# A change to a kernel

A Trainium2 kernel in raw Bass. Each change is traced through the code before it is run; then its result is given, and at the end why.

## The inputs

From the reference program:

~~~python
kernel_name = 'mk_gnn_preln_d4_gnn_r32_6e41b1'
~~~

The reference program's inputs, by name, type and shape:

~~~text
x: float32 [3125, 64]
src: int32 [103125]
dst: int32 [103125]
edge_attr_64: float32 [103125, 64]
edge_weight: float32 [103125]
edge_weight_n2: float32 [103125]
L0_gnn_W: float32 [64, 64]
L0_gnn_b: float32 [64]
L0_gnn_eps: float32 []
L1_gnn_W: float32 [64, 64]
L1_gnn_b: float32 [64]
L2_gnn_W: float32 [64, 64]
L2_gnn_b: float32 [64]
L2_gnn_deg_coeff: float32 [2]
L2_gnn_coeff_param: float32 [3]
L2_gnn_scale_param: float32 [1]
L3_gnn_W1: float32 [64, 128]
L3_gnn_b1: float32 [128]
L3_gnn_W2: float32 [128, 64]
L3_gnn_b2: float32 [64]
L3_gnn_bn_gamma: float32 [64]
L3_gnn_bn_beta: float32 [64]
~~~

## The kernel

This version passes the check below. Parts that the changes do not touch are left out, as marked.

~~~python
import numpy as np
import concourse.bass as bass
from concourse import mybir
from contextlib import ExitStack
N = 3125
E = 103125
D = 64
P = 128
HID = 128
NB = -(-N // P)
NP_ = NB * P
GROUP = 8 * P
SPAN = 64
NG = -(-E // GROUP)
NT = -(-E // P)
TPP = 7
WIN = 8
A = 8
BW = -(-N // A)
NPAIR = -(-N // (WIN * 4 * 2))
NWIN = NPAIR * 8
ROWS = A * BW
ROW_BUFS = 4
# ... lines 24 to 26 left out
NTP = NT + BATCH + (NT + BATCH) % 2
CHANNELS = 3
# ... lines 29 to 32 left out
RING = 5
COUNT_BUFS = 10
MOST = 2048
def gnn(nc, x_in, src_g, dst_g, src_t, dst_t, dst_n, ew_t, ew2_t, edge_attr,
        w0T, b0, eps0, w1T, b1, w2, b2, deg_coeff, coeff_param, scale_param,
        w3a, b3a, w3b, b3b, bn_gamma, bn_beta, out):
    f32, bf16, f16, i32 = mybir.dt.float32, mybir.dt.bfloat16, mybir.dt.float16, mybir.dt.int32
    ALU, ACT, AX = mybir.AluOpType, mybir.ActivationFunctionType, mybir.AxisListType
    ds = bass.ds
    ctx = ExitStack()
    with ctx:
# ... lines 44 to 51 left out
        count = nc.dram_tensor("count", [NP_, NP_], f16)
# ... lines 53 to 68 left out
        ident = sb("ident", [P, P])
# ... lines 70 to 83 left out
        xc = sb("xc", [P, NB, D])
# ... lines 85 to 88 left out
        deg_rows = sb("deg_rows", [NB, P])
        inv_row = sb("inv_row", [NB, P])
        idx = sb("idx", [P, ROW_BUFS, 8], i32)
        pass_room = sb("pass_room", [P, ROW_BUFS * 8 * D + 2 * 8 * 2 * D + 2 * 8 * SPAN])
        in_window = sb("in_window", [P, 4, BATCH, WIN], f16)
        lhs_words, rhs_words = (4 * BATCH * n // 2 for n in (CHANNELS * A * WIN, BW + 1))
        visit_room = sb("visit_room", [P, lhs_words + rhs_words])
        stage = sb("stage", [P, 4, BW])
        deg_parts = sb("deg_parts", [D, NWIN])
        deg_sel = sb("deg_sel", [D, WIN])
        deg_out = sb("deg_out", [NWIN // 4, 4, WIN])
# ... lines 100 to 104 left out
        many = sb("many", [NB, P])
        many_blocks = sb("many_blocks", [NB, 1])
        gather_i = sb("gather_i", [1, 1], i32)
# ... lines 108 to 113 left out
        coef = sb("coef", [P, 24])
        zero_h = sb("zero_h", [P, P], f16)
        zeros = sb("zeros", [P, BW + 1])
        arena = sb("arena", [P, max(NP_ + 4 * RING * BW, NTP * CHANNELS * A // 2, 8 * NP_ // 2)])
        rows_words, msg_words = ROW_BUFS * 8 * D, 2 * 8 * 2 * D
        rows_in = pass_room[:, 0:rows_words].rearrange("p (s n) -> p s n", s=ROW_BUFS)
        msg_ea = pass_room[:, rows_words:rows_words + msg_words].rearrange("p (s t n) -> p s t n", s=2, t=8)
        onehot = pass_room[:, rows_words + msg_words:rows_words + msg_words + 8 * SPAN]
        window_lhs = visit_room[:, 0:lhs_words].bitcast(f16).rearrange("p (k t n) -> p k t n", k=4, t=BATCH)
        window_rhs = visit_room[:, lhs_words:].bitcast(f16).rearrange("p (k t n) -> p k t n", k=4, t=BATCH)
        def prep(n, dt=f32):
            v = arena[:, n * TPP * P:(n + 1) * TPP * P]
            return v if dt == f32 else v.bitcast(dt)
        edge_values = arena[:, 0:NTP * CHANNELS * A // 2].bitcast(f16).rearrange("p (c a t) -> p c a t", c=CHANNELS, a=A)
        acc_flat = acc[:, :]
        x_flat, h_flat, xc_flat = (t[:, :, :].rearrange("p b d -> p (b d)") for t in (x, h, xc))
        inv_bc = arena[:, 0:NP_]
# ... lines 131 to 139 stand in the diff
        hT = hT_all[0:D, :]
        unit_hi = hT_all[:, 0:NP_ // 2].bitcast(f16)
        unit_lo = hT_all[:, NP_ // 2:NP_].bitcast(f16)
        unit_hi_lo = arena[:, 2 * RING * BW + NP_:2 * RING * BW + NP_ + NP_ // 2].bitcast(f16)
        stage_count = stage[:, :, :].bitcast(f16)[0:D, :, 0:BW]
        hidden = rows_in[:, 0:2, :]
        win_ps = pb("win_ps", [P, 2, 512])
        agg_ps = pb("agg_ps", [P, 2, 512])
        misc = pb("misc", [P, 4, 512])
# ... lines 149 to 154 stand in the diff
                 "iota_made bounds_ok ranges_ok ident_ok rhs_ones zero_ok prep_sp_z prep_sp "
                 "tables_ok var_ready std_ready h_ready table_st tr_ready tr_taken z_ready mm_ready "
                 "idx_ready idx_copied msg_ready oh_ready agg_done pass_done "
                 "in_window_ok visit_ready visit_done win_done staged deg_parts_ok "
                 "deg_mm deg_copied deg_st deg_ld rdeg_ok "
                 "wh_ready norm2_ready norm_ready inv_ready inv_tr inv_copied inv_st inv_ld "
                 "cos_ready pn_ready sub_done clamp_ready tb_ready gain_ready prop_done prop_taken "
                 "prop_tr hid_ready hid_act out_ready out_act bn_var bn_std bn_done bn_tr "
                 "pool_ranges most_ready most_mm one_ready one_mm h_scaled "
                 "x_ready out_st dve_seq act_seq gp_seq count_pad many_ok many_mm gather_ok acc_cleared "
# ... lines 165 to 173 left out
        count_ld = [sem(f"count_ld{i}") for i in range(COUNT_BUFS)]
        base_ld = [sem(f"base_ld{i}") for i in range(RING)]
        block = ctx.enter_context(nc.Block())
        HALF = [NG - NG // 2, NG // 2]
# ... lines 178 to 182 left out
        def masked(eng, value, mask):
            low = nc.s_assert_within(value & mask, 0, mask, skip_runtime_bounds_check_because="it is masked")
            return eng.snap(low)
        def load_ranges(eng, regs, it, groups):
            eng.reg_load(regs[0:10 * groups], ranges[0:1, ds(it * 10, 10 * groups)])
# ... lines 188 to 190 left out
        def window_ranges(engine, k, link):
            lo_bc, hi_bc = prep(6)[0:NG, 0:NT], prep(7)[0:NG, 0:NT]
            lo_cand, end_cand = window_slots(k)
            row = window_row[:, 2 * k:2 * k + 2]
            link(engine.tensor_scalar(row[:, 0:1], row_of[:, :], 4.0 * WIN, float(k * WIN), ALU.mult, ALU.add))
# ... lines 196 to 216 left out
        def load_choice(eng):
            eng.wait_ge(s["gather_ok"], 1)
            return eng.value_load(gather_i[0:1, 0:1], min_val=0, max_val=NB * P * P)
        @block.sync
        def _(sp):
# ... lines 222 to 228 left out
            for n, a in enumerate((deg_coeff, coeff_param, scale_param, eps0)):
                at = (0, 2, 5, 6)[n]
                sp.dma_start(coef[:, at:at + a.shape[1]], a.partition_broadcast(P)).then_inc(s["coef_in"], 16)
# ... lines 232 to 235 left out
            for d, n, g in ((tile_lo_d, 6, group_lo), (tile_hi_d, 7, group_hi)):
                sp.dma_start(prep(n), d[:].rearrange("(o t) -> o t", o=1).partition_broadcast(P)).then_inc(s["bounds_ld"], 16)
                sp.dma_start(g[:, :], d[0:NG * 8].rearrange("(g t) -> g t", t=8)).then_inc(s["bounds_ld"], 16)
# ... lines 239 to 248 left out
            def load_ea(it, half, use):
                sp.wait_ge(group_done[half], use + 1)
                sp.dma_start(msg_ea[:, half, :, D:2 * D], edges_of(it).rearrange("(p t) d -> p t d", p=P)).then_inc(ea_in[half], 16)
# ... lines 252 to 261 left out
            for k in range(4):
                sp.dma_start(base_T[NWIN * WIN + k * rows:NWIN * WIN + (k + 1) * rows, :].rearrange("r (a b) -> (r a) b", a=A),
                             zeros[0:rows * A, 0:BW]).then_inc(stage_st[k], 16)
                sp.dma_start(count[NWIN * WIN + k * rows:NWIN * WIN + (k + 1) * rows, 0:ROWS].rearrange("r (a b) -> r a b", a=A),
                             zeros[0:rows * A, :].bitcast(f16)[:, 0:BW]).then_inc(stage_st[k], 16)
            sp.dma_start(count[:, ROWS:NP_].rearrange("(b p) n -> p b n", p=P),
                         bc(zeros[:, :].bitcast(f16)[:, 0:NP_ - ROWS], 1, NB)).then_inc(s["count_pad"], 16)
            sp.dma_start(deg_d[NWIN * WIN:NP_].rearrange("(o n) -> o n", o=1), zeros[0:1, 0:NP_ - NWIN * WIN]).then_inc(s["deg_st"], 16)
# ... lines 270 to 276 left out
            def store_windows(it, first, end):
                for k in range(first, end):
                    sp.wait_ge(s["staged"], it * 4 + k + 3)
                    sp.dma_start(base_T[ds(it * 32 + k * WIN, WIN), :].rearrange("d (a b) -> a d b", a=A),
                                 stage[D:P, k, :]).then_inc(stage_st[k], 16)
                    sp.dma_start(count[ds(it * 32 + k * WIN, WIN), 0:ROWS].rearrange("d (a b) -> a d b", a=A),
                                 stage_count[:, k, :]).then_inc(stage_st[k], 16)
            def feed_group(it, m, quad):
                store_windows(it, 0, 1)
                if not isinstance(it, int) or it + AHEAD + ROW_BUFS < NG:
# ... lines 287 to 291 left out
            last_quad = (NG - AHEAD - ROW_BUFS) // ROW_BUFS
            with sp.Fori(0, last_quad) as i:
# ... lines 294 to 297 left out
            for it in range(2 * NPAIR + 2, NG):
                load_ea(it, it % 2, it // 2)
            sp.wait_ge(s["deg_copied"], 1)
            sp.dma_start(deg_d[0:NWIN * WIN].rearrange("(j w d) -> w j d", j=4, d=WIN), deg_out[:, :, :]).then_inc(s["deg_st"], 16)
            sp.wait_ge(s["deg_st"], 32)
            sp.dma_start(deg_rows[:, :], deg_d[:].rearrange("(b p) -> b p", p=P)).then_inc(s["deg_ld"], 16)
            gather = load_choice(sp)
# ... lines 305 to 311 stand in the diff
            with sp.If(gather > 0):
                store_table(1)
            with sp.Else():
                count_loop(sp, lambda q, k, use: load_count(0, q, k))
                sp.sem_inc(s["table_st"], 16)
                for q in range(COUNT_BUFS // 2):
                    load_count(1, q, q)
            clamped = load_clamped(sp)
            with sp.If(clamped > 0):
                sp.wait_ge(s["inv_copied"], 1)
                sp.dma_start(inv_norm_d[:].rearrange("(b p) -> b p", p=P), inv_row[:, :]).then_inc(s["inv_st"], 16)
                sp.wait_ge(s["inv_st"], 16)
                sp.dma_start(inv_bc, inv_norm_d[:].rearrange("(o n) -> o n", o=1).partition_broadcast(P)).then_inc(s["inv_ld"], 16)
            with sp.Fori(0, A) as a:
# ... lines 326 to 332 stand in the diff
                for q in range(COUNT_BUFS // 2, COUNT_BUFS):
                    load_count(1, q, q)
                with sp.Fori(1, NB // COUNT_BUFS) as i:
                    for k in range(COUNT_BUFS):
                        load_count(1, i * COUNT_BUFS + k, k)
                for q in range(NB // COUNT_BUFS * COUNT_BUFS, NB):
                    load_count(1, q, q % COUNT_BUFS)
                sp.sem_inc(s["table_st"], 16)
# ... lines 341 to 345 left out
        def _(gp):
            acc_i = acc_flat.bitcast(i32)
            nc.gpsimd.iota(row_of_i[:, :], [[0, 1]], base=0, channel_multiplier=1).then_inc(s["iota_made"], 1)
            nc.gpsimd.iota(acc_i[:, 0:NP_], [[1, NP_]], base=0, channel_multiplier=0).then_inc(s["iota_made"], 1)
            gp.sem_inc(s["tb_ready"], RING)
            steps = [0]
            def link(ins):
                steps[0] += 1
                ins.then_inc(s["gp_seq"], 1)
                gp.wait_ge(s["gp_seq"], steps[0])
# ... lines 356 to 359 left out
            gp.sem_inc(s["pool_ranges"], 1)
# ... lines 361 to 363 left out
            def gather_rows(p, it, buf, ready, signal, **add):
                gp.wait_ge(ready, max(p - 1, 0) * NG + it + 1 if isinstance(it, int) else gp.snap(groups, min_val=0) + 1)
# ... lines 366 to 373 left out
            def gather_pass(p):
                def one(it, half, use):
                    gp.wait_ge(group_done[half], HALF[half] * p + 1 + use)
                    nc.gpsimd.tensor_copy(idx[:, half, :], src_group[:, ds(it * 8, 8)]).then_inc(s["idx_copied"], 1)
# ... lines 378 to 393 left out
            clamped = load_clamped(gp)
            with gp.If(clamped > 0):
                with gp.Fori(0, A) as a:
                    for k in range(NB):
                        gp.wait_ge(base_ld[k % RING], (a * (NB // RING) + k // RING + 1) * 16)
                        gp.wait_ge(s["clamp_ready"], a * NB + k + 1)
                        nc.gpsimd.tensor_tensor(base_in[:, k % RING, :], base_in[:, k % RING, :],
                                                clamp_t[:, k % RING, :], ALU.mult).then_inc(s["tb_ready"], 1)
# ... lines 402 to 404 left out
        def _(act):
            done = [0]
            def link(ins):
                done[0] += 1
                ins.then_inc(s["act_seq"], 1)
                act.wait_ge(s["act_seq"], done[0])
            act.sem_inc(s["staged"], 2)
# ... lines 412 to 415 left out
            for m in range(ROW_BUFS):
                nc.scalar.copy(idx[:, m, :], src_group[:, m * 8:(m + 1) * 8]).then_inc(s["idx_ready"], 1)
            std(0)
            act.wait_ge(s["prep_sp_z"], 1)
            for v in (prep(5)[:, 0:NT], coef[:, 7:8]):
                link(nc.scalar.activation(v, v, ACT.Abs))
                link(nc.scalar.activation(v, v, ACT.Exp, scale=-1.0))
                link(nc.scalar.activation(v, v, ACT.Ln, bias=1.0))
            nc.scalar.activation(coef[:, 2:5], coef[:, 2:5], ACT.Exp).then_inc(s["prep_sp"], 1)
            def take_transposed(n):
                for q in range(TR_GROUPS):
                    w = min(4, NB - 4 * q) * P
                    act.wait_ge(s["tr_ready"], n * TR_GROUPS + q + 1)
                    nc.scalar.copy(hT[:, q * 512:q * 512 + w], misc[0:D, q % 3, 0:w]).then_inc(s["tr_taken"], 1)
            take_transposed(0)
            def relu_group(m, quad, last=False):
                act.wait_ge(row_in[m], quad * P + P)
                act.wait_ge(group_done[m % 2], quad * 2 + m // 2 + 1)
                nc.scalar.activation(msg_ea[:, m % 2, :, 0:D], rows_in[:, m, :].rearrange("p (t d) -> p t d", d=D),
                                     ACT.Relu).then_inc(s["msg_ready"], 1)
                if not last:
                    nc.scalar.copy(idx[:, m, :], src_group[:, ds(quad * (8 * ROW_BUFS) + 8 * (ROW_BUFS + m), 8)]).then_inc(s["idx_ready"], 1)
            def take_windows(it, first, end):
                for k in range(first, end):
                    act.wait_ge(s["win_done"], it * 4 + k + 1)
                    nc.scalar.copy(deg_parts[:, ds(it * 4 + k, 1)], win_ps[0:D, k % 2, BW:BW + 1])
                    act.wait_ge(stage_st[k], it * 32 + 32)
                    nc.scalar.copy(stage_count[:, k, :], win_ps[0:D, k % 2, 0:BW])
                    nc.scalar.copy(stage[D:P, k, :], win_ps[D:P, k % 2, 0:BW]).then_inc(s["staged"], 1)
            def finish_group(it, m, quad):
                take_windows(it, 0, 1)
                later = isinstance(it, int) and it + AHEAD + ROW_BUFS >= NG
                relu_group((m + AHEAD) % ROW_BUFS, quad + (m + AHEAD) // ROW_BUFS, later)
                take_windows(it, 1, 4)
            for it in range(AHEAD):
                relu_group(it, 0)
            last_quad = (NG - AHEAD - ROW_BUFS) // ROW_BUFS
            with act.Fori(0, last_quad) as i:
                for m in range(ROW_BUFS):
# ... lines 455 to 464 stand in the diff
                    if layer == 0:
                        take_transposed(1)
                with act.Else():
                    if layer == 0:
                        act.sem_inc(s["tr_taken"], TR_GROUPS)
                    for j in range(0, 7, 2):
                        act.wait_ge(s["sum_done"], layer * 7 + j + 1)
                        w = sum_ps[j].shape[-1]
                        nc.scalar.copy(sums[:, j * 512:j * 512 + w], sum_ps[j]).then_inc(s["sums_ready"], 1)
# ... lines 474 to 479 left out
            clamped = load_clamped(act)
            with act.If(clamped > 0):
                take_transposed(3)
                act.wait_ge(s["inv_tr"], 1)
                nc.scalar.copy(inv_row[:, :], misc[0:NB, 3, 0:P]).then_inc(s["inv_copied"], 1)
                with act.Fori(0, A) as a:
                    for k in range(NB):
                        n = a * NB + k
                        act.wait_ge(s["cos_ready"], n + 1)
                        act.wait_ge(s["prop_done"], n + 1)
                        nc.scalar.activation(pos_t[:, k % RING, :], cos_ps[k % RING], ACT.Relu, scale=coef[:, 12:13])
                        nc.scalar.activation(neg_t[:, k % RING, :], cos_ps[k % RING], ACT.Relu, scale=coef[:, 13:14]).then_inc(s["pn_ready"], 1)
                    act.wait_ge(s["prop_done"], a * NB + NB + RING)
                    nc.scalar.copy(acc_flat[0:D, ds(a * BW, BW)], prop_ps).then_inc(s["prop_taken"], 1)
            with act.Else():
                for q in range(TR_GROUPS):
                    at, w = q * 512, min(4, NB - 4 * q) * P
# ... lines 497 to 509 stand in the diff
                w = min(4, NB - 4 * q) * P
                act.wait_ge(s["hid_ready"], q + 1)
                if q >= 2:
                    act.wait_ge(s["out_ready"], q - 1)
                nc.scalar.activation(hidden[:, q % 2, 0:w], misc[:, q % 2, 0:w], ACT.Relu, bias=b3a_c[:, :]).then_inc(s["hid_act"], 1)
                act.wait_ge(s["out_ready"], q + 1)
                nc.scalar.activation(hT[:, q * 512:q * 512 + w], misc[0:D, 2 + q % 2, 0:w], ACT.Identity, bias=col64[:, 0:1]).then_inc(s["out_act"], 1)
# ... lines 517 to 519 left out
        def _(dve):
            done = [0]
            def link(ins):
                done[0] += 1
                ins.then_inc(s["dve_seq"], 1)
                dve.wait_ge(s["dve_seq"], done[0])
# ... lines 526 to 530 left out
            v.memset(window_rhs[:, :, :, BW:BW + 1], 1.0)
            v.memset(dst_tile[:, NT:NTP], float(NOWHERE))
# ... lines 533 to 535 left out
            link(v.tensor_copy(iota_node[:, :], acc_flat.bitcast(i32)[:, 0:NP_]))
            v.tensor_copy(iota_bw[:, :], iota_node[:, 0:BW])
            v.memset(agg_ps[:, :, :], 0.0)
            link(v.tensor_scalar(ident[:, :], iota_node[:, 0:P], row_of[:, :], None, ALU.is_equal))
            v.tensor_copy(ident_h[:, :], ident[:, :])
            v.memset(acc_flat, 0.0)
            v.tensor_reduce(deg_sel[:, :], ident[0:D, 0:D].rearrange("p (a d) -> p d a", d=WIN), AX.X, ALU.add).then_inc(s["ident_ok"], 1)
            dve.wait_ge(s["dst_nat_in"], 16)
            nat = prep(0, i32).rearrange("p (t e) -> p t e", t=TPP)
            v.tensor_reduce(tile_lo[:, :], nat, AX.X, ALU.min)
            v.tensor_reduce(tile_hi[:, :], nat, AX.X, ALU.max).then_inc(s["bounds_ok"], 1)
            def layernorm_relu(n):
                link(v.tensor_reduce(stat[:, 0, :], x[:, :, :], AX.X, ALU.add))
# ... lines 549 to 555 left out
                v.scalar_tensor_tensor(h[:, :, :], xc[:, :, :], 0.0, bc(stat[:, 3, :], 2, D), ALU.max, ALU.mult).then_inc(s["h_ready"], 1)
# ... lines 557 to 575 left out
            v.tensor_copy(coef[:, 7:8], coef[:, 5:6]).then_inc(s["prep_sp_z"], 1)
# ... lines 577 to 585 left out
            v.tensor_reduce(base_most[:, 0:1], cut, AX.X, ALU.max).then_inc(s["most_ready"], 1)
# ... lines 587 to 626 left out
            dve.sem_inc(s["ranges_ok"], 1)
# ... lines 628 to 638 left out
            for a in range(A):
                last = v.tensor_scalar(edge_values[:, 0, a, 0:NT], chunk_h[:, :], float(a), None, ALU.is_equal)
            link(last)
            for c in range(2):
                link(v.tensor_tensor(edge_values[:, 1 + c, :, 0:NT], edge_values[:, 0, :, 0:NT], bc(base_parts[:, c, :], 1, A), ALU.mult))
            dve.sem_inc(s["gain_ready"], RING)
# ... lines 645 to 654 left out
            def take_agg(rows):
                total = acc_flat[0:rows, ds(dve.snap(prev, min_val=0, max_val=NP_), SPAN)]
                dve.wait_ge(s["agg_done"], aggs)
                return v.tensor_tensor(total, total, agg_ps[0:rows, 0, 0:SPAN], ALU.add)
            def onehots(it, first, end, rows):
                with dve.Fori(first, end, SPAN) as b:
                    take_agg(rows)
                    v.tensor_tensor(onehot[:, :].rearrange("p (t n) -> p t n", t=8), bc(iota_node[:, ds(b, SPAN)], 1, 8),
                                    bc(dst_group[:, ds(it * 8, 8)], 2, SPAN), ALU.is_equal).then_inc(s["oh_ready"], 1)
                    dve.reg_mov(prev, b)
                    dve.reg_add(aggs, aggs, 1)
            def window_visits(it, k, first, end):
                with dve.Fori(first, end, BATCH) as t:
                    dve.wait_ge(s["visit_done"], used[k])
                    v.tensor_tensor(in_window[:, k, :, :], bc(iota_node[:, ds(it * 32 + k * WIN, WIN)], 1, BATCH),
                                    bc(dst_tile[:, ds(t, BATCH)], 2, WIN), ALU.is_equal).then_inc(s["in_window_ok"], 1)
                    for j in range(BATCH):
                        v.tensor_scalar(window_rhs[:, k, j, 0:BW], iota_bw[:, :], src_mod[:, ds(t + j, 1)], None, ALU.is_equal)
                    dve.wait_ge(s["in_window_ok"], visit)
                    v.tensor_tensor(window_lhs[:, k, :, :].rearrange("p t (c d) -> p t c d", d=WIN),
                                    bc(edge_values[:, :, :, ds(t, BATCH)].rearrange("p c a t -> p t (c a)"), 3, WIN),
                                    bc(in_window[:, k, :, :], 2, CHANNELS * A), ALU.mult).then_inc(s["visit_ready"], 1)
                    dve.reg_add(visit, visit, 1)
                    dve.reg_mov(used[k], visit)
            def group(p, it, r, windows):
# ... lines 680 to 685 stand in the diff
                n_pairs = NPAIR if p == 0 else NG // 2
                with dve.Fori(0, n_pairs) as i:
                    r = load_ranges(dve, regs, i * 2, 2)
                    for m in range(2):
# ... lines 690 to 705 stand in the diff
            v.reciprocal(rdeg[:, :], rdeg[:, :])
            dve.wait_ge(s["mm_ready"], 1)
            node_ps = misc_flat[:, 0:NB * D].rearrange("p (b d) -> p b d", d=D)
            link(v.tensor_tensor(xc[:, :, :], node_ps, bc(b_bc[:, 0, :], 1, NB), ALU.add))
            link(v.scalar_tensor_tensor(x_flat, xc_flat, 0.0, x_flat, ALU.max, ALU.add))
            dve.wait_ge(s["table_st"], 16)
            layernorm_relu(1)
            gather = load_choice(dve)
            def source_sums(layer):
                with dve.If(gather > 0):
                    v.memset(acc_flat[0:D, :], 0.0).then_inc(s["acc_cleared"], 1)
                    dve.wait_ge(s["acc_cleared"], layer + 1)
                    edge_pass(layer + 1)
                    v.memset(sums[D:P, :], 0.0)
                    if layer == 0:
                        dve.wait_ge(s["tr_taken"], 2 * TR_GROUPS)
                        v.tensor_tensor(sums[0:D, :], acc_flat[0:D, 0:NP_], hT, ALU.add).then_inc(s["sums_ready"], 7)
                    else:
                        v.tensor_copy(sums[0:D, :], acc_flat[0:D, 0:NP_]).then_inc(s["sums_ready"], 7)
                with dve.Else():
                    v.tensor_copy(h_parts[:, :, 0:D], h[:, :, :]).then_inc(s["parts_seq"], 1)
                    dve.wait_ge(s["parts_seq"], 2 * layer + 1)
                    v.tensor_tensor(xc[:, :, :], h[:, :, :], h_parts[:, :, 0:D], ALU.subtract).then_inc(s["parts_seq"], 1)
                    dve.wait_ge(s["parts_seq"], 2 * layer + 2)
                    v.tensor_scalar(h_parts[:, :, D:P], xc[:, :, :], float(MOST), None, ALU.mult).then_inc(s["parts_ready"], 1)
# ... lines 731 to 737 stand in the diff
                        dve.wait_ge(s["sum_done"], layer * 7 + j + 1)
                        v.tensor_copy(sums[:, j * 512:(j + 1) * 512], sum_ps[j]).then_inc(s["sums_ready"], 1)
            source_sums(0)
            dve.wait_ge(s["mm_ready"], 2)
            link(v.tensor_tensor(xc[:, :, :], node_ps, bc(rdeg[:, :], 2, D), ALU.mult))
            link(v.tensor_tensor(xc[:, :, :], xc[:, :, :], bc(b_bc[:, 1, :], 1, NB), ALU.add))
# ... lines 744 to 750 left out
            v.tensor_reduce(stat[:, 0, :], xc[:, :, :], AX.X, ALU.add).then_inc(s["norm2_ready"], 1)
# ... lines 752 to 755 left out
            v.tensor_reduce(short[:, :], stat[:, 0, :], AX.X, ALU.add).then_inc(s["short_ok"], 1)
            dve.wait_ge(s["short_mm"], 1)
            v.tensor_copy(short_i[:, :], win_ps[0:1, 0, 0:1]).then_inc(s["clamp_ok"], 1)
            def clamp(a, k):
                dve.wait_ge(s["tb_ready"], a * NB + k + 1)
                v.tensor_scalar(clamp_t[:, k % RING, :], inv_bc[:, ds(a * BW, BW)], stat[:, 2, k:k + 1], 1.0 / COS_EPS,
                                ALU.mult, ALU.min).then_inc(s["clamp_ready"], 1)
            def combine(a, k):
                dve.wait_ge(s["pn_ready"], a * NB + k + 1)
                pos = pos_t[:, k % RING, :]
                v.tensor_tensor(pos, pos, neg_t[:, k % RING, :], ALU.subtract).then_inc(s["sub_done"], 1)
                dve.wait_ge(s["tb_ready"], a * NB + k + 1 + RING)
                dve.wait_ge(s["sub_done"], a * NB + k + 1)
                v.tensor_tensor(pos, pos, base_in[:, k % RING, :], ALU.mult).then_inc(s["gain_ready"], 1)
            def weigh(a, k):
                dve.wait_ge(s["pn_ready"], a * NB + k + 1)
                pos = pos_t[:, k % RING, :]
                v.scalar_tensor_tensor(pos, cos_ps[k % RING], coef[:, 17:18], pos, ALU.mult, ALU.add).then_inc(s["sub_done"], 1)
            def gain(a, k):
                dve.wait_ge(base_ld[k % RING], (a * (NB // RING) + k // RING + 1) * 16)
                dve.wait_ge(s["sub_done"], a * NB + k + 1)
                pos = pos_t[:, k % RING, :]
                v.tensor_tensor(pos, pos, base_in[:, k % RING, :], ALU.mult).then_inc(s["gain_ready"], 1)
            clamped = load_clamped(dve)
# ... lines 780 to 788 left out
            with dve.Else():
                v.tensor_scalar(stat[:, 3, :], stat[:, 2, :], UNIT, None, ALU.mult).then_inc(s["unit_ready"], 1)
                dve.wait_ge(s["unit_ready"], 1)
                for half in (unit[:, :, 0:D], unit[:, :, D:P]):
                    v.tensor_tensor(half, h[:, :, :], bc(stat[:, 3, :], 2, D), ALU.mult).then_inc(s["unit_ready"], 1)
                v.tensor_scalar(xc_flat, h_flat, coef[:, 18:19], None, ALU.mult)
                for q in range(TR_GROUPS):
# ... lines 796 to 798 left out
                    v.tensor_tensor(unit_lo[:, at:at + w], misc[:, q % 3, 0:w], unit_hi[:, at:at + w], ALU.subtract).then_inc(s["unit_done"], 1)
# ... lines 800 to 825 left out
        def _(pe):
            mm = nc.tensor.matmul
            for half in range(2):
                pe.sem_inc(group_done[half], 1)
            pe.sem_inc(s["agg_done"], 1)
            pe.sem_inc(s["visit_done"], 1)
            pe.sem_inc(s["prop_done"], RING)
            pe.wait_ge(s["ident_ok"], 1)
            def transpose_nodes(n):
                for q in range(TR_GROUPS):
                    if n * TR_GROUPS + q >= 3:
                        pe.wait_ge(s["tr_taken"], n * TR_GROUPS + max(q - 2, 0))
                    for b in range(4 * q, min(4 * q + 4, NB)):
                        last = nc.tensor.transpose(misc[0:D, q % 3, (b % 4) * P:(b % 4 + 1) * P], h[:, b, :], ident[:, :])
                    last.then_inc(s["tr_ready"], 1)
            def node_product(w):
                for b in range(NB):
                    last = mm(misc_flat[:, b * D:(b + 1) * D], lhsT=hT[:, b * P:(b + 1) * P], rhs=w[:, :], start=True, stop=True)
                last.then_inc(s["mm_ready"], 1)
# ... lines 845 to 847 left out
            nc.tensor.transpose(misc[0:1, 3, 0:P], base_most[:, 0:1], ident[:, :]).then_inc(s["most_mm"], 1)
            pe.wait_ge(s["one_ready"], 1)
            mm(misc[:, 3, P:P + 1], lhsT=ones_row[:, :], rhs=base_most[0:1, 1:2], start=True, stop=True).then_inc(s["one_mm"], 1)
            pe.wait_ge(s["weights_in"], 16 * 15)
            pe.sem_inc(s["count_used"], COUNT_BUFS)
# ... lines 853 to 858 left out
            def window_visits(it, k, first, end):
                bank = win_ps[:, k % 2, 0:BW + 1]
                zero_row = zeros[:, 0:(BW + 1) // 2].bitcast(f16)
                pe.wait_ge(s["staged"], it * 4 + k + 1)
                mm(bank, lhsT=zero_h[:, :], rhs=zero_row, start=True, stop=False)
                with pe.Fori(first, end, BATCH) as _t:
                    pe.wait_ge(s["visit_ready"], visit)
                    for j in range(BATCH):
                        rhs = window_rhs[:, k, j, :]
                        mm(bank, lhsT=window_lhs[:, k, j, 0:P], rhs=rhs, start=False, stop=False)
                        last = mm(bank[D:P], lhsT=window_lhs[:, k, j, P:P + D], rhs=rhs, start=False, stop=False)
                    last.then_inc(s["visit_done"], 1)
                    pe.reg_add(visit, visit, 1)
                mm(bank[:, 0:1], lhsT=zero_h[:, :], rhs=zero_h[:, 0:1], start=False, stop=True).then_inc(s["win_done"], 1)
            def group(p, it, half, use, r, windows):
                rows = P if p == 0 else D
                with pe.Fori(r[0], r[1], SPAN) as _b:
                    if p == 0:
                        pe.wait_ge(s["msg_ready"], it + 1)
                        pe.wait_ge(ea_in[half], use * 16 + 16)
                    else:
                        pe.wait_ge(gather_in[half], use * P + P * (HALF[half] * (p - 1) + 1))
                    pe.wait_ge(s["oh_ready"], aggs)
                    for j in range(8):
                        lhsT = msg_ea[:, half, j, :] if p == 0 else rows_in[:, half, j * D:(j + 1) * D]
                        last = mm(agg_ps[0:rows, 0, 0:SPAN], lhsT=lhsT, rhs=onehot[:, j * SPAN:(j + 1) * SPAN],
                                  start=j == 0, stop=j == 7)
                    last.then_inc(s["agg_done"], 1)
                    pe.reg_add(aggs, aggs, 1)
                mm(misc[0:1, 3, 0:1], lhsT=zero_h[:, 0:1], rhs=zero_h[:, 0:1], start=True, stop=True).then_inc(group_done[half], 1)
# ... lines 889 to 911 stand in the diff
            def source_sums(layer):
                with pe.If(gather > 0):
                    if layer == 0:
                        pe.wait_ge(s["h_ready"], 2)
                        transpose_nodes(1)
                    edge_pass(layer + 1)
                with pe.Else():
                    if layer == 0:
                        pe.sem_inc(s["tr_ready"], TR_GROUPS)
                    pe.wait_ge(s["parts_ready"], layer + 1)
                    pe.wait_ge(s["tr_taken"], (2, 4)[layer] * TR_GROUPS)
                    for j in range(7):
                        w = sum_ps[j].shape[-1]
                        mm(sum_ps[j], lhsT=zero_h[:, :], rhs=zeros[:, 0:w // 2].bitcast(f16), start=True, stop=False)
                    def product(q, k, use):
                        if layer == 0:
                            pe.wait_ge(s["diag_ok"], q + 1)
                        else:
                            pe.wait_ge(count_ld[k], count_loads(k, 1, use))
# ... lines 931 to 937 stand in the diff
                        mm(sum_ps[j][:, 0:1], lhsT=zero_h[:, :], rhs=zero_h[:, 0:1], start=False, stop=True).then_inc(s["sum_done"], 1)
                pe.wait_ge(s["sums_ready"], 7 * layer + 7)
            source_sums(0)
            for b in range(NB):
                last = mm(misc_flat[:, b * D:(b + 1) * D], lhsT=sums[:, b * P:(b + 1) * P], rhs=w1[:, :], start=True, stop=True)
            last.then_inc(s["mm_ready"], 1)
            pe.wait_ge(s["h_ready"], 3)
            transpose_nodes(2)
            pe.wait_ge(s["tr_taken"], 3 * TR_GROUPS)
# ... lines 947 to 953 stand in the diff
                mm(prop_ps, lhsT=wh[:, k, :], rhs=pos_t[:, k % RING, :], start=k == 0, stop=k == NB - 1).then_inc(s["prop_done"], 1)
            pe.sem_inc(s["prop_taken"], 1)
            clamped = load_clamped(pe)
            with pe.If(clamped > 0):
                transpose_nodes(3)
                pe.wait_ge(s["tr_taken"], 4 * TR_GROUPS)
                nc.tensor.transpose(misc[0:NB, 3, 0:P], stat[:, 2, :], ident[:, :]).then_inc(s["inv_tr"], 1)
                pe.wait_ge(s["inv_copied"], 1)
                pe.wait_ge(s["h_scaled"], 1)
                with pe.Fori(0, A) as a:
                    for step in range(NB + 3):
                        if step < NB:
# ... lines 966 to 972 stand in the diff
                    if q >= 3:
                        pe.wait_ge(s["tr_taken"], 3 * TR_GROUPS + q - 2)
                        pe.wait_ge(s["unit_done"], q - 2)
                    for b in range(4 * q, min(4 * q + 4, NB)):
                        last = nc.tensor.transpose(misc[:, q % 3, (b % 4) * P:(b % 4 + 1) * P], unit[:, b, :], ident[:, :])
# ... lines 978 to 993 stand in the diff
            source_sums(1)
            for q in range(TR_GROUPS):
                w = min(4, NB - 4 * q) * P
                if q >= 2:
                    pe.wait_ge(s["hid_act"], q - 1)
                mm(misc[:, q % 2, 0:w], lhsT=w3[:, :], rhs=sums[:, q * 512:q * 512 + w], start=True, stop=False)
                mm(misc[:, q % 2, 0:w], lhsT=w3ea[D:P, :], rhs=acc_flat[D:P, q * 512:q * 512 + w], start=False, stop=True).then_inc(s["hid_ready"], 1)
# ... lines 1001 to 1003 left out
                mm(misc[0:D, 2 + q % 2, 0:w], lhsT=w3o[:, :], rhs=hidden[:, q % 2, 0:w], start=True, stop=True).then_inc(s["out_ready"], 1)
            pe.wait_ge(s["bn_done"], 1)
            for b in range(NB):
                last = nc.tensor.transpose(misc_flat[:, b * D:(b + 1) * D], acc_flat[0:D, b * P:(b + 1) * P], ident[0:D, 0:D])
            last.then_inc(s["bn_tr"], 1)
def _by_group(a, pad=None):
    whole = (NG - 1) * GROUP
    tail = a[E - GROUP:].copy()
# ... lines 1012 to 1014 left out
    return np.ascontiguousarray(full.reshape(NG, P, 8).transpose(1, 0, 2).reshape(P, NG * 8))
# ... lines 1016 to 1054 left out
~~~

## The check

Each version is built for the chip and then run in the instruction-level simulator with its race detector on. The run must end, and the outputs must be finite and agree with the reference within bounds. A version can fail by a data race, a semaphore race, a deadlock, NaN or inf, wrong values, a read of memory that it has not written, or a refusal by the build. The simulator fills memory that was never written with NaN and refuses most reads of bytes that still belong to an earlier tile.

## Change 1, to the kernel above

~~~diff
--- before.py
+++ after.py
@@ -131,9 +131,10 @@
         rings = arena[:, NP_:NP_ + 4 * RING * BW].rearrange("p (r s w) -> p r s w", r=4, s=RING)
         base_in, pos_t, clamp_t, neg_t = (rings[:, r] for r in range(4))
         tile_words = NP_ // 2
-        count_tiles = [room[:, n * tile_words:(n + 1) * tile_words].bitcast(f16)
-                       for room, n in [(visit_room, n) for n in range(2)] + [(pass_room, n) for n in range(3)]
-                       + [(arena, n) for n in range(5)]]
+        visit_tiles, pass_tiles, arena_tiles = (
+            [room[:, n * tile_words:(n + 1) * tile_words].bitcast(f16) for n in range(tiles)]
+            for room, tiles in ((visit_room, 2), (pass_room, 3), (arena, 5)))
+        count_tiles = (visit_tiles + arena_tiles + pass_tiles, visit_tiles + pass_tiles + arena_tiles)
         sums = arena[:, 5 * tile_words:5 * tile_words + NP_]
         h_parts = arena[:, 5 * tile_words + NP_:6 * tile_words + NP_].bitcast(f16).rearrange("p (b c) -> p b c", b=NB)
         unit = arena[:, 0:NP_].rearrange("p (b c) -> p b c", b=NB)
@@ -149,6 +150,7 @@
         misc_flat = misc[:, :, :].rearrange("p a b -> p (a b)")
         cos_ps = [win_ps[:, 0, 0:BW], win_ps[:, 1, 0:BW], agg_ps[:, 0, 0:BW], agg_ps[:, 1, 0:BW], misc[:, 3, 0:BW]]
         prop_ps = misc[0:D, 2, 0:BW]
+        prop_banks = misc[0:D, 1:3, 0:BW]
         sum_ps = [win_ps[:, 0, :], win_ps[:, 1, :], agg_ps[:, 0, :], agg_ps[:, 1, :], misc[:, 0, :], misc[:, 1, :],
                   misc[:, 2, 0:NP_ - 6 * 512]]
         names = ("dst_nat_in edges_in tiles_in coef_in weights_in nodes_in bounds_st bounds_ld ranges_st ranges_ld "
@@ -305,7 +307,9 @@
             def load_count(layer, q, k):
                 first = layer == 1 and isinstance(q, int) and q < COUNT_BUFS
                 sp.wait_ge(s["count_used"], NB + COUNT_BUFS if first else layer * NB + q + 1)
-                sp.dma_start_transpose(count_tiles[k], count[:, ds(q * P, P)]).then_inc(count_ld[k], 16)
+                if layer == 0 and k >= COUNT_BUFS - len(pass_tiles):
+                    sp.wait_ge(s["pass_done"], 1)
+                sp.dma_start_transpose(count_tiles[layer][k], count[:, ds(q * P, P)]).then_inc(count_ld[k], 16)
             for k in range(4):
                 sp.wait_ge(stage_st[k], 32 * (2 * NPAIR + 1))
             sp.wait_ge(s["count_pad"], 16)
@@ -326,7 +330,10 @@
                 for k in range(NB):
                     sp.wait_ge(s["gain_ready"], a * NB + k + 1)
                     sp.dma_start(base_in[:, k % RING, :], base_T[k * P:(k + 1) * P, ds(a * BW, BW)]).then_inc(base_ld[k % RING], 16)
-            sp.wait_ge(s["prop_done"], A * NB + RING)
+            with sp.If(clamped > 0):
+                sp.wait_ge(s["prop_taken"], A + 1)
+            with sp.Else():
+                sp.wait_ge(s["prop_taken"], A + 2)
             with sp.If(gather > 0):
                 store_table(3)
             with sp.Else():
@@ -455,10 +462,10 @@
                     finish_group(i * ROW_BUFS + m, m, i)
             for it in range(last_quad * ROW_BUFS, 2 * NPAIR):
                 finish_group(it, it % ROW_BUFS, it // ROW_BUFS)
+            act.wait_ge(s["deg_mm"], 1)
+            nc.scalar.copy(deg_out[:, :, :].rearrange("w j d -> w (j d)"), win_ps[0:NWIN // 4, 0, 0:4 * WIN]).then_inc(s["deg_copied"], 1)
             for it in range(2 * NPAIR + AHEAD, NG):
                 relu_group(it % ROW_BUFS, it // ROW_BUFS, True)
-            act.wait_ge(s["deg_mm"], 1)
-            nc.scalar.copy(deg_out[:, :, :].rearrange("w j d -> w (j d)"), win_ps[0:NWIN // 4, 0, 0:4 * WIN]).then_inc(s["deg_copied"], 1)
             gather = load_choice(act)
             def take_sums(layer):
                 with act.If(gather > 0):
@@ -497,13 +504,19 @@
                     act.wait_ge(s["tr_ready"], 3 * TR_GROUPS + q + 1)
                     nc.scalar.copy(unit_hi[:, at:at + w], misc[:, q % 3, 0:w])
                     nc.scalar.copy(unit_hi_lo[0:D, at:at + w], misc[0:D, q % 3, 0:w]).then_inc(s["tr_taken"], 1)
-                with act.Fori(0, A) as a:
-                    for k in range(NB):
-                        act.wait_ge(s["cos_ready"], a * NB + k + 1)
-                        act.wait_ge(s["prop_done"], a * NB + k + 1)
-                        nc.scalar.activation(pos_t[:, k % RING, :], cos_ps[k % RING], ACT.Relu, scale=coef[:, 16:17]).then_inc(s["pn_ready"], 1)
-                    act.wait_ge(s["prop_done"], a * NB + NB + RING)
-                    nc.scalar.copy(acc_flat[0:D, ds(a * BW, BW)], prop_ps).then_inc(s["prop_taken"], 1)
+                def positive(a, k):
+                    act.wait_ge(s["cos_ready"], a * NB + k + 1)
+                    act.wait_ge(s["prop_done"], a * NB + k + 1)
+                    nc.scalar.activation(pos_t[:, k % RING, :], cos_ps[k % RING], ACT.Relu, scale=coef[:, 16:17]).then_inc(s["pn_ready"], 1)
+                for k in range(3):
+                    positive(0, k)
+                with act.Fori(0, A // 2) as i:
+                    for half in range(2):
+                        a = i * 2 + half
+                        for k in range(3, NB + 3):
+                            positive(a, k)
+                        act.wait_ge(s["prop_done"], a * NB + NB + RING)
+                        nc.scalar.copy(acc_flat[0:D, ds(a * BW, BW)], prop_banks[:, half, :]).then_inc(s["prop_taken"], 1)
             std(3)
             take_sums(1)
             for q in range(TR_GROUPS):
@@ -680,6 +693,12 @@
                 onehots(it, r[0], r[1], P if p == 0 else D)
                 for k in range(4 if windows else 0):
                     window_visits(it, k, r[2 + 2 * k], r[3 + 2 * k])
+            def check_degrees():
+                dve.wait_ge(s["deg_ld"], 16)
+                link(v.tensor_scalar(many[:, :], deg_rows[:, :], float(MOST), None, ALU.is_gt))
+                v.tensor_reduce(many_blocks[:, :], many[:, :], AX.X, ALU.add).then_inc(s["many_ok"], 1)
+                dve.wait_ge(s["many_mm"], 1)
+                v.tensor_copy(gather_i[:, :], win_ps[0:1, 1, P:P + 1]).then_inc(s["gather_ok"], 1)
             def edge_pass(p):
                 rows = P if p == 0 else D
                 dve.reg_mov(prev, NP_)
@@ -690,16 +709,13 @@
                         group(p, i * 2 + m, r[m], p == 0)
                 for it in range(2 * n_pairs, NG):
                     group(p, it, load_ranges(dve, regs, it, 1)[0], False)
+                if p == 0:
+                    check_degrees()
                 take_agg(rows).then_inc(s["pass_done"], 1)
                 dve.wait_ge(s["pass_done"], p + 1)
             edge_pass(0)
             dve.wait_ge(s["tr_taken"], TR_GROUPS)
             v.scalar_tensor_tensor(hT, hT, coef[0:D, 15:16], acc_flat[0:D, 0:NP_], ALU.mult, ALU.add).then_inc(s["z_ready"], 1)
-            dve.wait_ge(s["deg_ld"], 16)
-            link(v.tensor_scalar(many[:, :], deg_rows[:, :], float(MOST), None, ALU.is_gt))
-            v.tensor_reduce(many_blocks[:, :], many[:, :], AX.X, ALU.add).then_inc(s["many_ok"], 1)
-            dve.wait_ge(s["many_mm"], 1)
-            v.tensor_copy(gather_i[:, :], win_ps[0:1, 1, P:P + 1]).then_inc(s["gather_ok"], 1)
             v.tensor_scalar(w1[D:P, :], w1[D:P, :], 1.0 / MOST, None, ALU.mult)
             v.tensor_scalar(w3[D:P, :], w3[D:P, :], 1.0 / MOST, None, ALU.mult)
             link(v.tensor_scalar(rdeg[:, :], win_ps[:, 1, 0:NB], 1.0, None, ALU.add))
@@ -731,7 +747,7 @@
                     if layer == 0:
                         def own(q, k, use):
                             dve.wait_ge(count_ld[k], count_loads(k, 0, use))
-                            diagonal = count_tiles[k][:, ds(q * P, P)]
+                            diagonal = count_tiles[0][k][:, ds(q * P, P)]
                             v.tensor_tensor(diagonal, diagonal, ident_h[:, :], ALU.add).then_inc(s["diag_ok"], 1)
                         count_loop(dve, own)
                     for j in range(1, 7, 2):
@@ -889,23 +905,29 @@
                 if windows:
                     for k in range(4):
                         window_visits(it, k, r[2 + 2 * k], r[3 + 2 * k])
+            def sum_degrees():
+                pe.wait_ge(s["staged"], 2 + NWIN)
+                for j in range(4):
+                    w = NWIN // 4
+                    last = mm(win_ps[0:w, 0, j * WIN:(j + 1) * WIN], lhsT=deg_parts[:, j * w:(j + 1) * w], rhs=deg_sel[:, :], start=True, stop=True)
+                last.then_inc(s["deg_mm"], 1)
+            def sum_many():
+                pe.wait_ge(s["many_ok"], 1)
+                nc.tensor.transpose(win_ps[:, 1, 0:NB], deg_rows[:, :], ident[0:NB, 0:NB])
+                mm(win_ps[0:1, 1, P:P + 1], lhsT=many_blocks[:, :], rhs=many_blocks[:, :], start=True, stop=True).then_inc(s["many_mm"], 1)
             def edge_pass(p):
                 n_pairs = NPAIR if p == 0 else NG // 2
                 with pe.Fori(0, n_pairs) as i:
                     r = load_ranges(pe, regs, i * 2, 2)
                     for m in range(2):
                         group(p, i * 2 + m, m, i, r[m], p == 0)
+                if p == 0:
+                    sum_degrees()
                 for it in range(2 * n_pairs, NG):
+                    if p == 0 and it == NG - 1:
+                        sum_many()
                     group(p, it, it % 2, it // 2, load_ranges(pe, regs, it, 1)[0], False)
             edge_pass(0)
-            pe.wait_ge(s["staged"], 2 + NWIN)
-            for j in range(4):
-                w = NWIN // 4
-                last = mm(win_ps[0:w, 0, j * WIN:(j + 1) * WIN], lhsT=deg_parts[:, j * w:(j + 1) * w], rhs=deg_sel[:, :], start=True, stop=True)
-            last.then_inc(s["deg_mm"], 1)
-            pe.wait_ge(s["many_ok"], 1)
-            nc.tensor.transpose(win_ps[:, 1, 0:NB], deg_rows[:, :], ident[0:NB, 0:NB])
-            mm(win_ps[0:1, 1, P:P + 1], lhsT=many_blocks[:, :], rhs=many_blocks[:, :], start=True, stop=True).then_inc(s["many_mm"], 1)
             pe.wait_ge(s["z_ready"], 1)
             node_product(w0)
             gather = load_choice(pe)
@@ -931,7 +953,7 @@
                         for j in range(7):
                             w = sum_ps[j].shape[-1]
                             last = mm(sum_ps[j], lhsT=h_parts[:, ds(q, 1), :].rearrange("p o m -> p (o m)"),
-                                      rhs=count_tiles[k][:, j * 512:j * 512 + w], start=False, stop=False)
+                                      rhs=count_tiles[layer][k][:, j * 512:j * 512 + w], start=False, stop=False)
                         last.then_inc(s["count_used"], 1)
                     count_loop(pe, product)
                     for j in range(7):
@@ -947,7 +969,7 @@
             node_product(w2s)
             pe.wait_ge(s["short_ok"], 1)
             mm(win_ps[0:1, 0, 0:1], lhsT=short[:, :], rhs=short[:, :], start=True, stop=True).then_inc(s["short_mm"], 1)
-            def propagate(a, k, wh):
+            def propagate(a, k, wh, prop_ps):
                 if k == 0:
                     pe.wait_ge(s["prop_taken"], a + 1)
                 pe.wait_ge(s["gain_ready"], a * NB + k + 1 + RING)
@@ -966,7 +988,7 @@
                             mm(cos_ps[step % RING], lhsT=hT[:, step * P:(step + 1) * P], rhs=hT[:, ds(a * BW, BW)],
                                start=True, stop=True).then_inc(s["cos_ready"], 1)
                         if step >= 3:
-                            propagate(a, step - 3, xc)
+                            propagate(a, step - 3, xc, prop_ps)
             with pe.Else():
                 pe.wait_ge(s["unit_ready"], 3)
                 for q in range(TR_GROUPS):
@@ -978,16 +1000,25 @@
                     last.then_inc(s["tr_ready"], 1)
                 pe.wait_ge(s["tr_taken"], 4 * TR_GROUPS)
                 pe.wait_ge(s["unit_done"], TR_GROUPS)
-                with pe.Fori(0, A) as a:
-                    for step in range(NB + 3):
-                        if step < NB:
-                            for half, last_half in ((unit_hi, False), (unit_lo, True)):
-                                last = mm(cos_ps[step % RING], lhsT=unit_hi_lo[:, step * P:(step + 1) * P],
-                                          rhs=half[:, ds(a * BW, BW)], start=not last_half, stop=last_half)
-                            last.then_inc(s["cos_ready"], 1)
-                        if step >= 3:
-                            propagate(a, step - 3, xc)
-            pe.wait_ge(s["prop_taken"], A + 1)
+                def cosines(a, k):
+                    for half, last_half in ((unit_hi, False), (unit_lo, True)):
+                        last = mm(cos_ps[k % RING], lhsT=unit_hi_lo[:, k * P:(k + 1) * P],
+                                  rhs=half[:, ds(a * BW, BW)], start=not last_half, stop=last_half)
+                    last.then_inc(s["cos_ready"], 1)
+                for k in range(3):
+                    cosines(0, k)
+                pe.sem_inc(s["prop_taken"], 1)
+                with pe.Fori(0, A // 2) as i:
+                    for half in range(2):
+                        a = i * 2 + half
+                        after = masked(pe, a + 1, A - 1)
+                        for k in range(NB):
+                            propagate(a, k, xc, prop_banks[:, half, :])
+                            cosines(a if k + 3 < NB else after, (k + 3) % NB)
+            with pe.If(clamped > 0):
+                pe.wait_ge(s["prop_taken"], A + 1)
+            with pe.Else():
+                pe.wait_ge(s["prop_taken"], A + 2)
             for b in range(NB):
                 last = nc.tensor.transpose(misc_flat[:, b * D:(b + 1) * D], acc_flat[0:D, b * P:(b + 1) * P], ident[0:D, 0:D])
             last.then_inc(s["prop_tr"], 1)
~~~

### Trace

1. Hunks in order.
 (a) `count_tiles` becomes two lists: layer 0 visit(2), arena(5), pass(3); layer 1 visit, pass, arena.
 (b) `prop_banks = misc[0:D, 1:3, 0:BW]`: PSUM banks 1 and 2 of `misc`.
 (c) `load_count` waits `pass_done` for layer 0, slots 7 to 9.
 (d) SP waits `prop_taken` 9 or 10 instead of `prop_done` 205.
 (e) ACT copies `deg_out` before the last `relu_group`.
 (f) ACT unclamped loop: three `positive` steps ahead, two banks.
 (g) DVE `check_degrees` moves before the last `take_agg` of pass 0.
 (h) Tile indices in `own` and `product`.
 (i) PE `sum_degrees` moves before group 98, `sum_many` before group 100.
 (j) `propagate` takes its bank; PE unclamped loop is pipelined across `a`; waits on `prop_taken`.

2. Constants: NB=25, NP_=3200, NG=101, BW=391, NPAIR=49, NWIN=392, A=8, RING=5. Pass 0 loops over groups 0 to 97, then 98, 99, 100.

3. Degree sums. PE waits `staged` 2+392=394 before group 98. ACT gives 2 at the start and 392 in `take_windows`, the last in `finish_group(97)`. Could that call need group 98? It runs `relu_group` for 97+AHEAD. AHEAD's line is left out, but 3 would already stop the passing loop: the relu sits before windows 1 to 3 of group `it` and would need group it+1, which follows those windows on PE. So AHEAD is at most 2, and the relu needs at most group 97's `group_done`. The 394 arrives. `win_ps` bank 0 has then been read, so the new matmuls overwrite nothing live.

4. The chain to `deg_ld`. SP runs `load_ea` for 98, 99, 100; the last needs `group_done[0]` at 51, which is group 98. PE does 98 after `sum_degrees`, with rows already relued. SP then waits `deg_copied`, given by ACT before its wait for group 98. It stores, reloads `deg_rows`, and `deg_ld` reaches 16. No cycle.

5. DVE against PE at group 100. PE: `if p == 0 and it == NG - 1: sum_many()` waits `many_ok`, and only then runs group 100. DVE gives `many_ok` after `group(p, 100, ...)`. Can DVE finish group 100 without PE? `onehots` runs `dve.Fori(first, end, SPAN)`. Trip 1 calls `take_agg`, waiting `agg_done` for group 99's last trip, which PE has done. DVE then writes `onehot` and leaves. `check_degrees` gets `many_mm` from PE, PE goes on to group 100, and the final `take_agg` follows.
 With a second trip in group 100, DVE would wait for an `agg_done` that PE has not reached: a deadlock. So the last group must span at most 64 nodes. E/N is 33, so with edges ordered by destination 1024 edges cover about 31 nodes. The input generator and padding lines are left out. The per-window tile ranges and one-span aggregation are built for sorted destinations; unsorted ones would make each of 392 windows visit nearly all 806 tiles. One trip is likely, not proven.

6. Banks and operands there. `sum_many` writes `win_ps` bank 1, whose last window ACT read before `staged` 394. DVE reads `gather_i`'s source there after `many_mm`, while PE writes `agg_ps` and `misc` bank 3: other banks. `rdeg` reads the transpose in bank 1 afterwards. The two matmuls in bank 1 use disjoint columns and neither accumulates over the other. `check_degrees` is traced once, so `link`'s count stays in order.

7. Does an earlier `gather_ok` disturb `tr_taken`? ACT adds a further TR_GROUPS in `take_sums(0)`. The first TR_GROUPS come from `take_transposed(0)`, long before on ACT, whose queue is strict FIFO; later ACT copies have been seen complete through `staged`. The wait cannot be met early.

8. Early layer 0 loads. SP can start before pass 0 ends. Visit tiles: SP waited `stage_st` at 32*99 for all four k, so every window is staged and `visit_room` has been read. Arena tiles, words 0 to 8000: `edge_values` is read by DVE window visits, also finished. Pass tiles: rows, messages and `onehot` are live until group 100, and slots 7, 8, 9 wait `pass_done` 1. DVE raises that on a `take_agg` that waited the last `agg_done`, so PE has finished reading. 10-3=7 matches the list.

9. Layer 1 slots 0 to 4 are visit and pass, loaded after `count_used` 35, meaning all 25 layer 0 products are done. Slot 2 now names another buffer per layer, but `count_ld[k]` counts by slot, so counts do not shift. `own` uses list 0, `product` uses `[layer]`. The rings and `unit` in arena are untouched until slots 5 to 9.

10. Propagation counts. PE issues `cosines` n=0,1,2, then for each n `propagate(n)` and `cosines(n+3)`: 203 in all. At a=7 `after` is 8&7=0, so columns stay within 3200; the last three are surplus. ACT consumes 3+8*25=203, its last wait being `cos_ready` 7*25+28=203. `pos_t` slots agree because 25%5=0. Cosine n+3 reuses the bank of n-2; `propagate(n)` waited gain n, so both ACT and DVE have read it. A middle trip, a=3: `propagate(3,0)` is n=75 and needs gain 75 from positive n=75, which ACT ran at a=2, k=25, before the copy of a=2. No cycle.

11. Double bank. `prop_taken` starts at 1+1=2. a=0 and a=1 pass; a=2 needs 3, ACT's copy of a=0, so bank 1 is free. ACT copies a after `prop_done` a*25+30, all 25 propagates. PE meanwhile writes the other bank. The Trainium skill (PSUM) says different banks do not collide and `first_mm` clears only its own bank. Cosines use `win_ps`, `agg_ps` and `misc` bank 3. Bank 1's earlier transposes are covered by `tr_taken` 28 and `unit_done` TR_GROUPS.

12. Surplus writes. ACT writes `pos_t` n=200 to 202 into arena. n=202 waits `prop_done` 203, so n=197 has been consumed. Are they still pending when SP loads arena tiles? SP waits `prop_taken` 10, the last ACT copy, behind them on strict FIFO ACT. The same copy follows `cos_ready` 203, so PE's reads of `unit_hi_lo` are over. PE waits 10 before reusing `misc`. The old `prop_done` wait would not have covered this; the new one does. The clamped branch keeps one bank and 9.

13. Weighing. The only found hazard is step 5, conditional on more than one 64-node span in the last group; destinations ordered as the ranges assume give one. The riskiest memory access, arena reload after the surplus cosines, is closed by `sp.wait_ge(s["prop_taken"], A + 2)`. The forecast is a pass, with deadlock as the alternative.

Verdict before the run: it passes the check (chance of passing: 80 in 100).

### Result

The version passed the check.

## Why change 1 passed

A near version failed with a data race:

~~~text
RaceCondition: Single-core race (core 0)
WRITE(pass_room) without proper synchronization with prior op READ(pass_room) which is Activation instruction #1394, but this WRITE is only synchronized with Activation instructions through #1393. The current op is SDMA packets on HWDGE queue of SP (qSPDynamicHW) engines 0,1,2,3,4,5,6,7,8,9,10,11,12,13,14,15 (#1037 on engine 0).
Prior Instruction I-2076 : ACT Activation wait:S[group_done0]>=51 out=[dt.float32@pass_room_set+2048:[[5120, 128], [128, 8], [1, 64]]] in=[dt.float32@pass_room_set:[[5120, 128], [1, 512]], 0, 1, 0] func=ActivationFunctionType.Relu  update:S[msg_ready]++1
[cut]
~~~

From that version to this one (the hunks that bear on the fault; 3 others are left out):

~~~diff
--- before.py
+++ after.py
@@ -132,7 +132,8 @@
         base_in, pos_t, clamp_t, neg_t = (rings[:, r] for r in range(4))
         tile_words = NP_ // 2
-        count_tiles = [room[:, n * tile_words:(n + 1) * tile_words].bitcast(f16)
-                       for room, n in [(visit_room, n) for n in range(2)] + [(pass_room, n) for n in range(3)]
-                       + [(arena, n) for n in range(5)]]
+        visit_tiles, pass_tiles, arena_tiles = (
+            [room[:, n * tile_words:(n + 1) * tile_words].bitcast(f16) for n in range(tiles)]
+            for room, tiles in ((visit_room, 2), (pass_room, 3), (arena, 5)))
+        count_tiles = (visit_tiles + arena_tiles + pass_tiles, visit_tiles + pass_tiles + arena_tiles)
         sums = arena[:, 5 * tile_words:5 * tile_words + NP_]
         h_parts = arena[:, 5 * tile_words + NP_:6 * tile_words + NP_].bitcast(f16).rearrange("p (b c) -> p b c", b=NB)
@@ -307,5 +308,7 @@
                 first = layer == 1 and isinstance(q, int) and q < COUNT_BUFS
                 sp.wait_ge(s["count_used"], NB + COUNT_BUFS if first else layer * NB + q + 1)
-                sp.dma_start_transpose(count_tiles[k], count[:, ds(q * P, P)]).then_inc(count_ld[k], 16)
+                if layer == 0 and k >= COUNT_BUFS - len(pass_tiles):
+                    sp.wait_ge(s["pass_done"], 1)
+                sp.dma_start_transpose(count_tiles[layer][k], count[:, ds(q * P, P)]).then_inc(count_ld[k], 16)
             for k in range(4):
                 sp.wait_ge(stage_st[k], 32 * (2 * NPAIR + 1))
~~~

The easiest place to break was reuse of `pass_room` by layer 0 count tiles. The change raises `gather_ok` inside `check_degrees`, before the last `take_agg`. SP can then start the loads while group 100 is unfinished; earlier, `gather_ok` came after `edge_pass(0)` and its `pass_done`, which protected the same tiles.

In the near version the slot order was visit, pass, arena, and `load_count` had no `pass_done` wait. The message names an Activation reading `pass_room` words 0 to 511 with wait `S[group_done0]>=51`: the Relu of group 100. Slot 2 there, `pass_room` words 0 to 1599, covers those words, so it is likely the writing DMA (the message gives only the SP queue). SP was synchronized through #1393, and the Relu is #1394.

The passing version puts pass tiles in slots 7 to 9 and adds `sp.wait_ge(s["pass_done"], 1)` for them. That increment follows the last `agg_done`; PE's matmuls for it waited `msg_ready` 101, raised by that Relu. The chain therefore covers the read. Slots 0 to 6 touch `visit_room` and `arena`, whose window readers finished before `stage_st` 32*99.

The deciding rule, ordering a write after the earlier read, comes from the message; the ordering chain comes from the code.

On a chip. No chip run of this version is shown, and a pass in the simulator leaves that open.

The trace in hindsight. The forecast was right. Step 8 decided it: it names `pass_room` live until group 100 and closes on `pass_done`. It speaks of PE's reads; the Relu read is covered through `msg_ready`.

Step 4 misplaces two loads in "SP runs `load_ea` for 98, 99, 100": the printed loop is `range(2 * NPAIR + 2, NG)`, that is 100 only, so 98 and 99 must be loaded earlier, by lines left out. Its `group_done[0]` 51 and group 98 are correct.

Step 5 rests on left-out inputs and padding; the pass settles that this input does not hang in the last group. A last group wider than one 64-node span is not run. Step 3 infers a bound on AHEAD from the printed loop order, because AHEAD's own line is left out. Step 12's claim about the old `prop_done` wait is not run: the near version stopped at the earlier race.

To carry over. When a change raises a go-ahead semaphore earlier, list each buffer that its waiters overwrite and check that the last reader, on every engine, is ordered before that write by some remaining wait.
